# A change to a kernel

A Trainium2 kernel in raw Bass. Each change is traced through the code before it is run; then its result is given, and at the end why.

## The inputs

The reference program's inputs, by name, type and shape:

~~~text
x: float32 [32, 64, 1024]
itok_B_0_15: int32 [32]
itok_B_0_2: int32 [32]
itok_B_3_7: int32 [32]
L0_cond_weights: float32 [16, 64, 64]
L1_cond_weights: float32 [16, 64, 64]
L2_cond_W: float32 [1024, 1024]
L2_cond_lora_A: float32 [5, 1024, 32]
L2_cond_lora_B_w: float32 [1024, 32]
L3_cond_weight: float32 [8, 1024, 1024]
~~~

## The kernel

This version passes the check below. Parts that the changes do not touch are left out, as marked.

~~~python
import contextlib
import functools
import itertools
import numpy as np
import concourse.bass as bass
from concourse import mybir
F32 = mybir.dt.float32
F32R = mybir.dt.float32r
I32 = mybir.dt.int32
ALU = mybir.AluOpType
ACT = mybir.ActivationFunctionType
AX = mybir.AxisListType
P = 128
B, T, D = 32, 64, 1024
NC_, NL, R, NA = 16, 5, 32, 8
KT = D // P
PAIRS = B // 2
CH = 4
CT = B * T // CH
CB = B // CH
CP = PAIRS // CH
# ... lines 22 to 27 left out
SEL = 4
RING = 12
UNIT = 2 * D
HALF = KT // 2
# ... lines 32 to 59 left out
def build(nc, xt, indices, w0t, w1, wt, lora_a, lora_b, w3t, plan_c, eye_c, out):
    at = [1152]
    def sb(name, shape, dtype, offset=None):
        size = 4 * int(np.prod(shape[1:]))
        if offset is None:
            offset = at[0]
            at[0] += (size + 31) // 32 * 32
        return nc.alloc_sbuf_tensor_at(name, shape, dtype, offset=offset)
    xT = sb("xT", [P, KT, B * T], F32)
    aT_at = at[0]
    aT = sb("aT", [P, 2, KT, CT], F32R)
    ring_at = at[0]
    ring = sb("ring", [P, RING * UNIT], F32R)
    raw = sb("raw", [P, RAW, D], F32)
    stage_at = at[0]
    stage = sb("stage", [P, 2, D], F32)
    st_at = at[0]
    st = sb("st", [P, 2, 2, P], F32R)
    eye = sb("eye", [P, P + T], F32)
    plan = sb("plan", [1, HEAD + SLOTS], I32)
    toks = sb("toks", [1, 3, B], I32)
    cells_at = at[0]
    cells = sb("cells", [B, CELLS], F32)
    leaf_b = sb("leaf_b", [P, 2 * P], F32R)
    last_mix = sb("last_mix", [P, P], F32, offset=cells_at)
    last_row = raw[:, 0, :]
    asked = sb("asked", [B, B], I32)
    mix_tab = stage[:, 0, :]
    w1_s, w0_s = stage[:, 1, 0:D // 2], stage[:, 1, D // 2:D]
    by_parity = lambda ap: ap.rearrange("p g (c e n) -> p g c e n", e=2, n=T)
# ... lines 90 to 98 stand in the diff
    low_split = sb("low_split", [P, 2, CT], F32R, offset=b_at + 4 * CT)
    assert b_at + 4 * 3 * CT <= ring_at
    tiles_of = lambda half: slice(HALF, KT) if half == 1 else slice(0, HALF)
    cols_of = lambda half: slice(D // 2, D) if half == 1 else slice(0, D // 2)
    chunk = lambda c: slice(CT * c, CT * (c + 1))
    four = lambda ap: ap.rearrange("p (k n) -> p k n", k=HALF)
    ring_f = sb("ring_f", [P, RING * UNIT], F32, offset=ring_at)
# ... lines 106 to 112 stand in the diff
    both_of = lambda q: ring[:, 2 * UNIT * q:2 * UNIT * (q + 1)].rearrange("p (t k n) -> p t k n", t=2, k=HALF)
    kw = four(raw[:, 0:2, :].rearrange("p a n -> p (a n)"))
    stg = four(raw[:, 2:4, :].rearrange("p a n -> p (a n)"))
    b_raw = raw[:, 0, :]
    b_less = raw[:, 1, 0:CT]
    leaf_b_raw = raw[:, 1, CT:CT + 2 * P]
    a_raw = raw[:, 2:4, :].rearrange("p a n -> p (a n)")[:, 0:NL * KT * R]
    w1t, w2t, keep, b11 = out_block(2, 2), out_block(2, 3), out_block(1, 3), out_block(1, 2)
    later = w2t
    kw_flat, stg_flat = (raw[:, n:n + 2, :].rearrange("p a n -> p (a n)") for n in (0, 2))
    s1_flat = ring_f[:, (2 * w_slot(4) + 1) * UNIT:(2 * w_slot(4) + 2) * UNIT]
    flat_block = lambda src, a, half: src[a:a + 1, 2 - half:3 - half].rearrange("a b p k n -> p (a b k n)")
    diagonal_of = lambda ap: ap.rearrange("p (k m n) -> p (k m) n", k=HALF, n=P)[:, 0:HALF * HALF:HALF + 1, :]
# ... lines 126 to 131 stand in the diff
    first_unit = [as_leaf_w(ring[:, D // 2 * n:D // 2 * (n + 1)]) for n in range(4)]
    a22_r = four(ring[:, UNIT:2 * UNIT])
    quarter_r = lambda o, i: a22_r[:, 2 * (i - 1):2 * i, 2 * P * (o - 1):2 * P * o]
# ... lines 135 to 142 left out
    leaf_x_raw = {"B11": block4(1, 1), "T1": block4(1, 1), "T3": block4(1, 2), "B21": block4(2, 1), "T4": block4(2, 1),
                  "B22": block4(2, 2), "T2": block4(2, 2)}
    LEAF_UNITS = {"B11": 10, "T1": 11, "B21": 6, "T3": 7, "T2": 8, "B22": 9, "T4": 2}
    x_parts = lambda u: [ring[:, UNIT * u + D * n:UNIT * u + D * (n + 1)].rearrange("p (k n) -> p k n", k=2) for n in range(2)]
    leaf_x = {name: x_parts(u) for name, u in LEAF_UNITS.items()}
    LEAF = (("L1", "A11", "B11"), ("L5", "S1", "T1"), ("L2", "A12", "B21"), ("L6", "S2", "T2"), ("L3", "S4", "B22"),
            ("L7", "S3", "T3"), ("L4", "A22", "T4"))
# ... lines 150 to 156 left out
    ps = [nc.alloc_psum_tensor(f"ps{i}", [P, 2, 512], F32) for i in range(4)]
    ps_low = ps[2]
    l2_banks = [ps[i][:, j, :] for i in (0, 1, 3) for j in range(2)]
    NB = len(l2_banks)
    LEAF_AT = 4 * HALF
    def ps_l2(phase, j, o):
        return l2_banks[(HALF * (2 * phase + j) + o) % NB]
    ps_x, ps_y, ps_z = ([l2_banks[(LEAF_AT + 2 * n + o) % NB] for o in range(2)] for n in range(3))
    def bank_free(n):
        for name, first, count in (("c11", 0, KT), ("u3", KT, KT), ("R11", LEAF_AT, 2), ("R21", LEAF_AT + 2, 2),
                                   ("R12", LEAF_AT + 4, 2), ("c12", LEAF_AT + NB, KT)):
# ... lines 168 to 177 left out
    TAIL = (slice(768, 896), slice(896, D))
    def tail_ps(p, half):
        return (acc(p)[:, 1, 0:128], acc(1 - p)[:, 1, 0:128])[half]
# ... lines 181 to 187 stand in the diff
    for j in range(2):
        events += [(name, j, o) for name in ("P6", "P7") for o in range(HALF)]
    events += [(name, 0, o) for name, _, _ in LEAF for o in range(2)]
    for j in range(2):
        events += low_events(2 + j)
# ... lines 193 to 201 stand in the diff
    in_stg = lambda name: 16 * (IN_STG.index(name) + 1)
    sem = {}
    def s(name):
        if name not in sem:
            sem[name] = nc.alloc_semaphore(name)
        return sem[name]
    def wait_l2(eng, event):
        eng.wait_ge(s("l2"), at_event[event])
# ... lines 210 to 217 left out
    def adapter_raw(t):
        return in_two(raw[:, (t + 2) % RAW, :])
    def adapter_loaded(t, n):
# ... lines 221 to 226 stand in the diff
        return eng.value_load(plan[0:1, HEAD + slot:HEAD + slot + 1], min_val=0, max_val=2 ** WORD - 1)
    def get(word, field):
        return (word >> field[0]) & (2 ** field[1] - 1)
    def batches(word):
        return [get(word, BATCH0), get(word, BATCH1)]
    def ring_place(eng, word, field):
        return nc.s_assert_within(eng.snap(get(word, field) * (HALF * UNIT)), 0, (RING - HALF) * UNIT)
    def head(eng, i, lo, hi):
        return eng.value_load(plan[0:1, i:i + 1], min_val=lo, max_val=hi)
# ... lines 236 to 238 left out
    def end_slot(eng, n_slots):
# ... lines 240 to 242 left out
        return m, half, *(eng.value_load(plan[0:1, bass.ds(m + (HEAD - back), 1)], min_val=0, max_val=2 ** WORD - 1)
                          for back in range(2))
    def within(eng, value, lo, hi):
        return nc.s_assert_within(eng.snap(value), lo, hi)
    def out_part(row, part, rows=slice(0, T)):
        return out[bass.ds(row, 1), rows, END_COLS[part]].rearrange("a t d -> (a t) d")
    with nc.Block() as block:
        @block.sync
        def _(sp):
            block_of = lambda src, a, half: src[a:a + 1, 2 - half:3 - half].rearrange("a b p k n -> p (a b k) n")
            x_block = lambda half, c: block_of(xt, c, half)
            w_block = lambda out_half, in_half: block_of(wt, 2 - out_half, in_half)
            def load_x(n, half, c):
# ... lines 256 to 261 stand in the diff
                sp.dma_start(raw_of(w_slot(w)), w_block(out_half, in_half)).then_inc(s(f"w_in{w}"), 16)
            def load_stg(half, c):
                sp.dma_start(stg, x_block(half, c)).then_inc(s("stg"), 16)
            def load_kw(src):
                sp.dma_start(kw, src).then_inc(s("kw"), 16)
            def load_keep(c):
                sp.dma_start(keep, x_block(2, c)).then_inc(s("keep"), 16)
            for k in range(HALF):
                one = slice(k, k + 1)
                sp.dma_start(raw_of(w_slot(0))[:, one, :], w_block(1, 1)[:, one, :]).then_inc(s(f"w_in0_{k}"), 16)
                if k:
                    sp.dma_start(raw_of(x_slot(0))[:, one, :], x_block(1, 0)[:, one, :]).then_inc(s(f"x_in0_{k}"), 16)
# ... lines 274 to 276 left out
            load_x(1, 1, 1)
            sp.dma_start(a_raw, lora_a).then_inc(s("stg"), 16)
            load_x(2, 2, 0)
            sp.dma_start(b_raw, lora_b).then_inc(s("kw"), 16)
# ... lines 281 to 283 left out
            def load_later(half, c):
                sp.dma_start(later, x_block(half, c)).then_inc(s("later"), 16)
# ... lines 286 to 288 left out
            load_x(3, 2, 1)
# ... lines 290 to 292 left out
            sp.dma_start(b11, x_block(1, 0)).then_inc(s("b11"), 16)
            sp.wait_ge(s("seed"), HALF)
            sp.dma_start(t4_of(0), x_block(2, 0)).then_inc(s("B21_0"), 16)
            wait_l2(sp, ("C11", 1, 3))
            sp.dma_start(a22, w_block(2, 2)).then_inc(s("a22"), 16)
            sp.wait_ge(s("x_lo"), HALF * 6)
            load_keep(3)
            sp.wait_ge(s("w_lo"), HALF * 4)
            load_later(1, 3)
            sp.wait_ge(s("T4"), 1)
# ... lines 303 to 320 stand in the diff
                    sp.wait_ge(s("w_lo"), n * KT + (t + WBASE - RAW + 1))
                    src = w3t[bass.ds(e, 1), t * P:(t + 1) * P, :].rearrange("a p (q n) -> p (a q) n", q=2)
                    sp.dma_start(adapter_raw(t), src).then_inc(s(f"raw{t % RAW}"), 16)
            def first_adapters(k, t0):
# ... lines 325 to 331 stand in the diff
                    sp.dma_start(adapter_raw(t), src).then_inc(s(f"raw{t % RAW}"), 16)
            def store(p, word, name, summed=False):
                rows, single = batches(word), get(word, SINGLE)
                with sp.If(single < 1):
                    for h in range(2):
                        if summed:
                            sp.wait_ge(s("end_sum"), h + 1)
                        sp.dma_start(out[bass.ds(rows[h], 1), :, :].rearrange("a t d -> (a t) d"),
                                     stage[h * T:(h + 1) * T, p, :]).then_inc(s(name), 16)
                with sp.Else():
                    if summed:
                        sp.wait_ge(s("end_sum"), 2)
                    for t in range(0, T, T // 2):
                        sp.dma_start(out[bass.ds(rows[0], 1), t:t + T // 2, :].rearrange("a t d -> (a t) d"),
                                     stage[t:t + T // 2, p, :]).then_inc(s(name), 16)
            def store_last(p, rows, single):
                def store_cols(h, cols, name):
                    sp.dma_start(out[bass.ds(rows[h], 1), :, cols].rearrange("a t d -> (a t) d"),
# ... lines 350 to 379 left out
            for i in range(ENDS):
                word = step(i, word)
                if i == LOOK:
                    m, _, end_word, ahead = end_slot(sp, n_slots)
# ... lines 384 to 388 left out
            def last(p):
# ... lines 390 to 398 left out
        def _(pool):
            pool.wait_ge(s("eye"), 16)
            as_f32 = lambda ap: ap.bitcast(F32)
# ... lines 402 to 407 left out
            def slot_lo(i, word, tiles=(0, KT)):
# ... lines 409 to 411 left out
                for h in range(2):
                    pool.wait_ge(s("s_hi"), before_it + h + 1)
                    pool.tensor_tensor(x3_split(i, ks, P + h * T, T), xT[:, ks, bass.ds(which[h] * T, T)],
                                       as_f32(x3_split(i, ks, h * T, T)), ALU.subtract).then_inc(s("s_lo"), 1)
            def mixers(i, word):
# ... lines 417 to 421 left out
                for h, b in enumerate(batches(word)):
# ... lines 423 to 426 left out
                    pool.tensor_copy(st[:, i % 2, h, 0:T], as_f32(tab[:, bass.ds(c, 1), 0:T])).then_inc(s("st"), 1)
                    pool.wait_ge(s("st"), 4 * i + 2 * h + 1)
                    pool.tensor_copy(st[own, i % 2, h, T:P], as_f32(tab[own, bass.ds(c, 1), T:P])).then_inc(s("st"), 1)
# ... lines 430 to 451 left out
            pool.wait_ge(s("stg"), in_stg("B11_0"))
            pool.dma_start(stg_flat, flat_block(xt, 2, 1), accum_op=ALU.add).then_inc(s("T1"), 16)
            pool.wait_ge(s("w_in4"), 16)
            pool.dma_start(s1_flat, kw_flat, accum_op=ALU.add).then_inc(s("S1_sum"), 16)
            pool.wait_ge(s("S1_sum"), 16)
            pool.dma_start(kw_flat, flat_block(wt, 1, 2), accum_op=ALU.add).then_inc(s("S4"), 16)
            v = diagonal_of(s1_flat)
# ... lines 459 to 466 stand in the diff
            adapter_eyes(0, 0)
            word = slot_word(pool, 0)
            slot_lo(0, word, (0, HALF))
# ... lines 470 to 472 left out
            def step(i, earlier, word):
# ... lines 474 to 479 left out
                for w in ([], [earlier, word])[i] if i < 2 else [word]:
                    with pool.If(get(w, LOAD_A) > 0):
                        adapter_eyes(HALF, pool.snap(get(w, THIS)))
                    with pool.If(get(w, MORE) > 0):
                        adapter_eyes(0, pool.snap(get(w, THIS) + 1))
# ... lines 485 to 496 left out
        def _(act):
            act.dma_start(raw_of(x_slot(0))[:, 0, :], xt[0, 1, :, 0, :]).then_inc(s("x_in0_0"), 16)
            act.dma_start(eye[:, :], eye_c).then_inc(s("eye"), 16)
            act.dma_start(toks[:, :, :], indices).then_inc(s("toks"), 16)
            act.dma_start(asked[:, :], indices[:, 2, :].to_broadcast([B, B])).then_inc(s("consts"), 16)
            act.dma_start(cells[:, 0:C_SIZE], plan_c).then_inc(s("consts"), 16)
            as_f32 = lambda ap: ap.bitcast(F32)
            def w_hi(w, src, ks=slice(0, HALF)):
                act.activation(hi_of(w_slot(w))[:, ks, :], src[:, ks, :], ACT.Copy).then_inc(s("w_hi"), ks.stop - ks.start)
            def x_hi(n, src, ks=slice(0, HALF)):
                act.activation(hi_of(x_slot(n))[:, ks, :], src[:, ks, :], ACT.Copy).then_inc(s("x_hi"), ks.stop - ks.start)
            halves = (slice(0, 2), slice(2, HALF))
            def w_loaded(w):
                act.wait_ge(s(f"w_in{w}"), 16)
                for ks in halves:
                    w_hi(w, raw_of(w_slot(w)), ks)
            def x_loaded(n):
                act.wait_ge(s(f"x_in{n}"), 16)
                for ks in halves:
                    x_hi(n, raw_of(x_slot(n)), ks)
            def x_from(n, src, name, value):
                act.wait_ge(s(name), value)
                if src is not None:
# ... lines 520 to 529 stand in the diff
                    l = act.value_load(toks[0:1, 1, b:b + 1], min_val=0, max_val=NL - 1)
# ... lines 531 to 536 stand in the diff
            def low_cols(c):
                wait_l2(act, ("low", c, CP - 1))
                act.activation(low[:, :].rearrange("p (j n) -> p j n", n=P), low_parts_of(1), ACT.Copy).then_inc(s("low_cols"), 1)
# ... lines 540 to 547 stand in the diff
            def copy_out(event, phase, j, dst, name, os=range(HALF)):
                for o in os:
                    wait_l2(act, (event, j, o))
                    act.activation(dst[:, o, :], ps_l2(phase, j, o), ACT.Copy).then_inc(s(name), 1)
# ... lines 552 to 555 left out
            def seed(j, os):
                for o in os:
                    act.wait_ge(s("t1"), HALF * j + o + 1)
                    act.wait_ge(*bank_free(nth_bank(1, j, o)))
                    act.activation(ps_l2(1, j, o), out_block(2, j)[:, o, :], ACT.Copy).then_inc(s("seed"), 1)
            def leaf_w_hi(name):
                act.activation(leaf_w[name][0], leaf_w_raw(name), ACT.Copy).then_inc(s("leaf_w_hi"), 1)
# ... lines 563 to 565 left out
            def leaf_x_hi(name, before, sum_of=None):
# ... lines 567 to 571 left out
                act.activation(leaf_x[name][0], leaf_x_raw[name], ACT.Copy).then_inc(s("leaf_x_hi"), 1)
            def leaf_seed():
                for o in range(2):
                    wait_l2(act, ("L1", 0, o))
                    act.wait_ge(*bank_free(LEAF_AT + 2 + o))
                    act.activation(ps_y[o], ps_x[o], ACT.Copy).then_inc(s("leaf_seed"), 1)
            def leaf_out(event, src, dst, name):
                for o in range(2):
                    wait_l2(act, (event, 0, o))
                    act.activation(dst[:, o, :], src[o], ACT.Copy).then_inc(s(name), 1)
            def w_from(w, src, name, value):
                act.wait_ge(s(name), value)
# ... lines 584 to 589 left out
            act.activation(hi_of(w_slot(0))[:, 0, P:], raw_of(w_slot(0))[:, 0, P:], ACT.Copy).then_inc(s("w_hi_off"), 1)
            act.wait_ge(s("A11"), 1)
            act.activation(hi_of(w_slot(0))[:, 0, 0:P], raw_of(w_slot(0))[:, 0, 0:P], ACT.Copy).then_inc(s("w_hi"), 1)
# ... lines 593 to 600 left out
            act.wait_ge(s("stg"), in_stg("a"))
            act.activation(a_tab[:, :, :, 0, :].rearrange("p l k r -> p (l k) r"),
                           a_raw.rearrange("p (a r) -> p a r", r=R), ACT.Copy).then_inc(s("a_tab"), 1)
            x_loaded(2)
            act.wait_ge(s("mm"), 2)
            for e in range(2):
                rows = slice(T * e, T * (e + 1))
                act.activation(mix_tab_of(rows, e), by_parity(ps_low[rows, :, :])[:, :, :, e, :], ACT.Copy).then_inc(s("mix_tab"), 1)
            act.wait_ge(s("kw"), 16)
            act.activation(b_split[:, :], b_raw, ACT.Copy, scale=0.5).then_inc(s("b_split"), 1)
# ... lines 611 to 614 left out
            act.activation(b_diff[:, :], b_less, ACT.Copy, scale=0.5).then_inc(s("b_split"), 1)
            act.wait_ge(s("leaf_b"), 1)
            act.activation(leaf_b[:, :], leaf_b_raw, ACT.Copy, scale=0.5).then_inc(s("leaf_b"), 1)
            low_highs(0)
            act.wait_ge(s("a_tab"), 2)
            act.wait_ge(s("toks"), 16)
# ... lines 621 to 639 left out
            wait_l2(act, ("low", 1, 3))
# ... lines 641 to 654 left out
            x_from(7, keep, "T3", 2)
            u3(0, (3,))
            leaf_x_hi("B11", x_last[5])
            act.wait_ge(s("x_lo"), HALF * 8)
            u2(1, first_two)
            leaf_x_hi("T1", x_last[5], "T1")
            u2(1, last_two)
            leaf_x_hi("B21", x_last[6])
            leaf_x_hi("T3", x_last[6], "T3")
            act.wait_ge(s("T4"), 2)
            u3(1)
            leaf_x_hi("B22", x_last[7])
            leaf_seed()
            leaf_x_hi("T2", x_last[7], "T2")
            act.wait_ge(s("leaf_x"), in_leaf_x("lo T2"))
            leaf_out("L5", ps_z, out_block(2, 1)[:, 2:4, :], "R22")
            leaf_x_hi("T4", w_last[3], "T4")
# ... lines 672 to 690 stand in the diff
            wait_l2(act, ("C22", 1, 1))
            for t in range(HALF):
                adapter_hi(t, in_two(unit(KT + t, 0)), 0)
            def slot_hi(i, word, tiles=(0, KT)):
# ... lines 695 to 698 left out
                for h in range(2):
                    act.activation(x3_split(i, ks, h * T, T), xT[:, ks, bass.ds(which[h] * T, T)], ACT.Copy).then_inc(s("s_hi"), 1)
            def rows_hi(p):
                for h in range(2):
                    own = slice(h * T, (h + 1) * T)
                    act.activation(r_tile(h)[own, :], acc(p)[own, :, :].rearrange("p a n -> p (a n)"), ACT.Copy)\
                       .then_inc(s("r_hi"), 1)
            def mixed_cols(p, word):
                single = get(word, SINGLE)
# ... lines 708 to 728 left out
            act.activation(tab[:, :, 0:T], mix_tab.rearrange("p (c n) -> p c n", n=T), ACT.Copy).then_inc(s("tab_hi"), 1)
# ... lines 730 to 757 left out
            def last_rows(p, part):
                act.wait_ge(s("end_left"), part + 1)
                act.activation(last_row[:, END_COLS[part]], end_acc(p, part), ACT.Copy).then_inc(s("end_rows"), 1)
            def last(p):
# ... lines 762 to 773 left out
                act.activation(stage[:, p, END_COLS[1]], end_ps(p, 1), ACT.Copy).then_inc(s("end_out2"), 1)
                act.wait_ge(s("tail_mixed"), 2)
                act.activation(stage[:, p, TAIL[1]], tail_ps(p, 1), ACT.Copy).then_inc(s("end_out2"), 1)
# ... lines 777 to 797 left out
        def _(dve):
            as_f32 = lambda ap: ap.bitcast(F32)
            dve.wait_ge(s("x_in0_0"), 16)
            dve.tensor_copy(hi_of(x_slot(0))[:, 0, :], raw_of(x_slot(0))[:, 0, :]).then_inc(s("x_hi"), 1)
# ... lines 802 to 818 left out
            def x_lo(n, src=None, ks=slice(0, HALF)):
# ... lines 820 to 822 left out
                dve.tensor_tensor(lo_of(q)[:, ks, :], src[:, ks, :], as_f32(hi_of(q)[:, ks, :]), ALU.subtract)\
                   .then_inc(s("x_lo"), ks.stop - ks.start)
            halves = (slice(0, 2), slice(2, HALF))
# ... lines 826 to 828 left out
            def x_los(n, src=None):
                for ks in halves:
                    x_lo(n, src, ks)
            def t3(j):
                dve.wait_ge(s("keep"), 16 * (j + 1))
                if j == 0:
                    dve.wait_ge(s("stg"), in_stg("B12_0"))
                else:
                    dve.wait_ge(s("later"), 16)
                dve.tensor_tensor(keep, keep, later if j else stg, ALU.add).then_inc(s("T3"), 1)
            def t2(j):
# ... lines 840 to 842 left out
                else:
                    dve.wait_ge(s("stg"), in_stg("B11_1"))
                dve.tensor_tensor(stg, stg if j else b11, keep, ALU.add).then_inc(s("T2"), 1)
            def t4(j):
# ... lines 847 to 852 left out
                dve.tensor_tensor(t4_of(j), later if j else t4_of(0), stg, ALU.add).then_inc(s("T4"), 1)
            def leaf_w_sum(name, a, b, op):
                dve.tensor_tensor(leaf_w_raw(name), a, b, op).then_inc(s("leaf_w"), 1)
            def leaf_w_lo(name):
                dve.wait_ge(s("leaf_w_hi"), in_w_hi(name))
                hi, lo = leaf_w[name]
                dve.tensor_tensor(lo, leaf_w_raw(name), as_f32(hi), ALU.subtract).then_inc(s("leaf_w"), 1)
# ... lines 860 to 878 left out
            def leaf_x_lo(name):
                dve.wait_ge(s("leaf_x_hi"), in_x_hi(name))
                hi, lo = leaf_x[name]
                dve.tensor_tensor(lo, leaf_x_raw[name], as_f32(hi), ALU.subtract).then_inc(s("leaf_x"), 1)
            def leaf_add(event, src, other, dst, name, after=None):
                for o in range(2):
                    if after is not None:
                        dve.wait_ge(s(after[0]), after[1] + o)
                    if event is not None:
                        wait_l2(dve, (event, 0, o))
                    dve.tensor_tensor(dst[:, o, :], src[o], other[:, o, :], ALU.add).then_inc(s(name), 1)
            def tiles2(ap):
                return [ap[:, o, :] for o in range(2)]
            def s2():
                dve.wait_ge(s("w1t"), 16)
                dve.wait_ge(s("w2t"), 16)
                dve.wait_ge(s("kw"), 32)
                dve.tensor_tensor(kw, w1t, kw, ALU.subtract).then_inc(s("S2"), 1)
                dve.wait_ge(s("S2"), 1)
                dve.tensor_tensor(kw, kw, w2t, ALU.subtract).then_inc(s("S2"), 1)
            def s3():
                dve.wait_ge(s("S2"), 2)
                dve.tensor_tensor(w2t, w2t, w1t, ALU.subtract).then_inc(s("S3"), 1)
            def add_out(event, phase, j, src, dst, name, os=range(HALF)):
                for o in os:
                    wait_l2(dve, (event, j, o))
                    dve.tensor_tensor(dst[:, o, :], ps_l2(phase, j, o), src[:, o, :], ALU.subtract).then_inc(s(name), 1)
            c22 = lambda j: add_out("C22", 2, j, out_block(2, j + 2), out_block(2, j + 2), "c22")
            c12 = lambda j: add_out("C12", 2, j, out_block(1, j + 2), out_block(1, j + 2), "c12")
            def low_sum(c):
                v = low[:, :].rearrange("p (j n) -> p j n", n=P)
                dve.wait_ge(s("low_cols"), c + 1)
                dve.tensor_tensor(v, low_parts_of(0), v, ALU.add).then_inc(s("low_sum"), 1)
            def low_lows(c):
                for h, src in ((0, 0), (1, 2)):
                    dve.wait_ge(s("low_hi"), 5 * c + h + 1)
# ... lines 915 to 920 stand in the diff
            def plan_steps():
                used, done = [C_SIZE], [0]
                def cell(*shape):
# ... lines 924 to 974 left out
                first, order, last = cell(NA), cell(NA), cell(NA)
# ... lines 976 to 1062 left out
            def take(n=None):
                for _ in itertools.islice(making, n):
                    pass
# ... lines 1066 to 1072 left out
            for k in range(HALF):
# ... lines 1074 to 1080 left out
                if k == 2:
                    dve.wait_ge(s("toks"), 16)
# ... lines 1083 to 1087 left out
            dve.tensor_tensor(a_tab[:, :, :, 1, :].rearrange("p l k r -> p (l k) r"), a_raw.rearrange("p (a r) -> p a r", r=R),
                              as_f32(a_tab[:, :, :, 0, :].rearrange("p l k r -> p (l k) r")), ALU.subtract).then_inc(s("a_tab"), 1)
            x_los(2)
            dve.wait_ge(s("a_tab"), 2)
            for b, l in enumerate(loras):
                dve.tensor_copy(a_sel[:, b // 2, :, b % 2, :, :].rearrange("p k t r -> p k (t r)"),
                                as_f32(a_tab[:, bass.ds(l, 1), :, :, :].rearrange("p l k t r -> p (l k) (t r)")))\
                   .then_inc(s("a_sel0"), 1)
            w_los(1, raw_of(w_slot(1)))
            dve.wait_ge(s("kw"), 16)
            dve.tensor_tensor(b_less, b_raw[:, cols_of(1)], b_raw[:, cols_of(2)], ALU.subtract).then_inc(s("b_less"), 1)
            dve.tensor_tensor(leaf_b_raw, b_raw[:, 0:2 * P], b_raw[:, 2 * P:4 * P], ALU.subtract).then_inc(s("leaf_b"), 1)
# ... lines 1100 to 1102 left out
            for n, (v, src) in enumerate(((b_split, b_raw), (b_diff, b_less))):
                if n:
                    dve.wait_ge(s("b_split"), 3)
                dve.scalar_tensor_tensor(v[3 * R:, :], src[3 * R:, :], 0.5, as_f32(v[3 * R:, :]),
                                         ALU.mult, ALU.subtract).then_inc(s("b_split"), 1)
            low_lows(0)
            dve.wait_ge(s("leaf_b"), 2)
            dve.scalar_tensor_tensor(leaf_b[3 * R:, :], leaf_b_raw[3 * R:, :], 0.5, as_f32(leaf_b[3 * R:, :]),
                                     ALU.mult, ALU.subtract).then_inc(s("leaf_b"), 1)
# ... lines 1112 to 1137 left out
            leaf_x_sum("T1", block4(1, 2), block4(1, 1), ALU.subtract, "lo B11")
            leaf_x_sum("T3", block4(2, 2), block4(1, 2), ALU.subtract, "T1")
            leaf_x_lo("T1")
            mix_twice()
            take(3)
            leaf_x_lo("B21")
            leaf_x_lo("T3")
            take(3)
            leaf_x_lo("B22")
            leaf_x_sum("T2", block4(2, 2), block4(1, 1), ALU.subtract, "lo B22")
            leaf_x_sum("T4", block4(2, 1), block4(2, 2), ALU.subtract, "T2")
            leaf_x_lo("T2")
            v11, v21, v12, v22 = (out_block(2, 2 + j)[:, 2 * q:2 * q + 2, :] for j in range(2) for q in range(2))
            r11, r21, r12, r22 = (out_block(2, j)[:, 2 * q:2 * q + 2, :] for j in range(2) for q in range(2))
            leaf_add(None, tiles2(r22), v22, r22, "V22", ("R22", 1))
            leaf_x_lo("T4")
            leaf_add("L2", ps_x, v11, r11, "R11", ("u3", 1))
            x_los(8, stg)
            w_los(4, raw_of(w_slot(4)))
# ... lines 1157 to 1176 stand in the diff
                    dve.wait_ge(s("w_hi"), n * KT + (WBASE + t + 1))
                    dve.tensor_tensor(in_two(unit_of(t, 1)), adapter_raw(t), as_f32(in_two(unit_of(t, 0))), ALU.subtract)\
                       .then_inc(s("w_lo"), 1)
# ... lines 1180 to 1183 left out
            dve.tensor_tensor(tab[:, :, T:P], mix_tab.rearrange("p (c n) -> p c n", n=T), as_f32(tab[:, :, 0:T]), ALU.subtract)\
               .then_inc(s("tab_lo"), 1)
            n_slots = head(dve, N_SLOTS, SURE, SLOTS)
            def rows_lo(p, r_hi):
                for h in range(2):
                    own, other = slice(h * T, (h + 1) * T), slice((1 - h) * T, (2 - h) * T)
                    dve.wait_ge(s("r_hi"), r_hi + h + 1)
                    dve.tensor_tensor(r_tile(h)[other, :], acc(p)[own, :, :].rearrange("p a n -> p (a n)"),
                                      as_f32(r_tile(h)[own, :]), ALU.subtract).then_inc(s("r_lo"), 1)
            def mixed_sum(p, word, cols, name):
                single = get(word, SINGLE)
# ... lines 1195 to 1223 left out
            def last(p):
# ... lines 1225 to 1232 left out
            for i in range(ENDS):
                earlier, word = step(i, earlier, word)
                if i == LOOK:
                    m, half, _, ahead = end_slot(dve, n_slots)
# ... lines 1237 to 1247 left out
        def _(pe):
# ... lines 1249 to 1257 left out
            def leaf(nth, dst, start, ready=None, extra=()):
# ... lines 1259 to 1262 left out
                for o in range(2):
                    if ready is not None:
                        pe.wait_ge(*ready(o))
                    for k in range(2):
# ... lines 1267 to 1269 left out
                        last = pe.matmul(dst[o], w_lo[:, k, cs], x_hi[:, k, :], start=False, stop=k == 1 and not extra,
                                         skip_group_check=True)
                    if extra:
                        lhs, col, j = extra
                        last = delta(lhs, col + P * o, j, dst[o])
                    last.then_inc(s("l2"), 1)
            def main(w, n, dst, o, start, stop, ks=range(HALF)):
                whole_wait = o == 0
                qw, qx = w_slot(w), x_slot(n)
                for k in ks:
                    if whole_wait:
                        pe.wait_ge(s("w_lo"), HALF * w + (k // 2 + 1) * 2)
                        pe.wait_ge(s("x_lo"), HALF * n + (k // 2 + 1) * 2)
                    cs = slice(P * o, P * (o + 1))
                    pe.matmul(dst, hi_of(qw)[:, k, cs], hi_of(qx)[:, k, :], start=start and k == 0, stop=False, skip_group_check=True)
                    pe.matmul(dst, hi_of(qw)[:, k, cs], lo_of(qx)[:, k, :], start=False, stop=False, skip_group_check=True)
                    last = pe.matmul(dst, lo_of(qw)[:, k, cs], hi_of(qx)[:, k, :], start=False, stop=stop and k == HALF - 1,
                                     skip_group_check=True)
                return last
            def product(w, n, phase, j, start, stop, ready, os=range(HALF)):
                for o in os:
# ... lines 1291 to 1294 left out
                    main(w, n, ps_l2(phase, j, o), o, start, stop).then_inc(s("l2"), 1)
            def low_rank(c, upper, lower):
                if c:
                    pe.wait_ge(s("low_sum"), c)
                else:
                    pe.wait_ge(s("mix_tab"), 2)
                pe.wait_ge(s("x_lo"), HALF * (max(upper, lower) + 1))
                for j in range(CP):
                    pair = CP * c + j
                    pe.wait_ge(s("a_sel" if c else "a_sel0"), 2 * (pair + 1 - (CP if c else 0)))
                    for k in range(KT):
                        x = both_of(x_slot(upper if k >= HALF else lower))
                        last = pe.matmul(ps_low[:, j // 2, 2 * P * (j % 2):2 * P * (j % 2 + 1)],
# ... lines 1308 to 1316 stand in the diff
                    pe.wait_ge(s("leaf_b"), 3)
            def delta(lhs, col, j, dst, stop=True):
                return pe.matmul(dst, lhs[:, col:col + P], low_split[:, j, :], start=False, stop=stop, skip_group_check=True)
            def delta1(j, phase, o):
                return delta(b_split, D // 2 + P * o, j, ps_l2(phase, j, o)).then_inc(s("l2"), 1)
            def delta2(j, phase, o, stop=True):
                return delta(b_split, P * o, j, ps_l2(phase, j, o), stop).then_inc(s("l2"), 1)
            w, x = (hi_of(w_slot(0)), lo_of(w_slot(0))), (hi_of(x_slot(0)), lo_of(x_slot(0)))
            for k in range(HALF):
                for a, b in ((0, 0), (0, 1), (1, 0)):
# ... lines 1327 to 1330 left out
                    elif high:
                        pe.wait_ge(s("w_hi"), k + 1)
                        pe.wait_ge(s("x_hi"), k + 1)
                    elif b:
                        pe.wait_ge(s("x_lo"), k + 1)
                    else:
                        pe.wait_ge(s("w_lo"), k + 1)
                    for o in (1, 2, 3, 0) if high and k == 0 else range(HALF):
                        if high and k == 0 and o == 0:
                            pe.wait_ge(s("w_hi"), 1)
                        last = pe.matmul(ps_l2(0, 0, o), w[a][:, k, P * o:P * (o + 1)], x[b][:, k, :],
                                         start=high and k == 0, stop=k == HALF - 1 and a == 1, skip_group_check=True)
                        if k == HALF - 1 and a:
                            last.then_inc(s("l2"), 1)
            pe.wait_ge(s("w01i"), 2)
            for c in range(0, NC_ // 2, 2):
                two = slice(T * c, T * (c + 2))
                for g in range(2):
                    rows = slice(g * T, (g + 1) * T)
                    last = pe.matmul(ps_low[:, g, two], w0_s[rows, two], w1_s[rows, two], start=True, stop=True)
            last.then_inc(s("mm"), 2)
            product(0, 1, 0, 1, True, True, None, (0, 1))
            for j in range(2):
                low_rank(j, j, 2 + j)
                for o in range(HALF):
                    pe.wait_ge(s("t1"), HALF * j + o + 1)
                    main(1, 2 + j, ps_l2(0, j, o), o, False, False)
# ... lines 1358 to 1367 left out
            leaf(0, ps_x, True, lambda o: bank_free(LEAF_AT + o))
            leaf(1, ps_z, True, lambda o: bank_free(LEAF_AT + 4 + o), (b_split, 2 * P, 1))
            leaf(2, ps_x, False, lambda o: (s("leaf_seed"), o + 1), (b_split, 0, 0))
            leaf(3, ps_y, False, lambda o: (s("leaf_seed"), o + 1))
            leaf(4, ps_z, False, lambda o: (s("R22"), o + 1), (leaf_b, 0, 1))
            leaf(5, ps_y, False, lambda o: (s("U2"), o + 1))
            leaf(6, ps_y, False, lambda o: (s("U3"), o + 1), (b_split, 2 * P, 0))
            for j in range(2):
# ... lines 1376 to 1383 stand in the diff
                low_ready(2 + j)
                delta2(j, 2, 0)
                main(*p5, False, False, (2, 3))
                for o in range(1, HALF):
# ... lines 1388 to 1394 stand in the diff
            def slot_record(i):
                return record(slot_word(pe, i))
            def record(word):
                return (pe.snap(get(word, THIS) * KT), [ring_place(pe, word, f) for f in (PLACE_A, PLACE_B)],
                        get(word, SINGLE))
            def products(i, mine, passes, tiles):
                count8, offs, _ = mine
                for k in range(*tiles):
# ... lines 1403 to 1406 left out
                    for j, (start, part) in enumerate(passes):
# ... lines 1408 to 1410 left out
                        for n in range(2):
                            last = pe.matmul(acc(i)[:, n, :], x3_split(i, k, start, P),
# ... lines 1413 to 1415 left out
                    last.then_inc(s("steps"), 1)
# ... lines 1417 to 1424 left out
            def mix(p, single, st_count=None, lo_count=None):
                def mixed(h, dst, start, stop):
# ... lines 1427 to 1429 left out
                    for n in range(2):
                        last = pe.matmul(dst[:, n, :], st[:, p, h, :], r_tile(h)[:, 512 * n:512 * (n + 1)],
# ... lines 1432 to 1470 left out
            def slot_tail(i, earlier, mine):
                if i:
                    if i > 1:
                        pe.wait_ge(s("staged"), 2 * (i - 1))
                    else:
                        pe.wait_ge(s("low_sum"), CH)
                    mix((i - 1) % 2, earlier, 4 * i, 2 * i)
                slot_part(i, mine, True)
            def end_products(p, passes, part, tiles=(0, KT)):
                count8, offs, _ = end_record
                cols = END_COLS[part]
                for k in range(*tiles):
# ... lines 1483 to 1485 left out
                    for j, (start, split) in enumerate(passes):
                        last = pe.matmul(end_acc(p, part), x3_split(p, k, start, P),
                                         ring[:, bass.ds(off + (split * D + cols.start), cols.stop - cols.start)],
                                         start=(k == 0 and j == 0), stop=(k == KT - 1 and j == len(passes) - 1))
                if tiles[1] == KT:
                    last.then_inc(s("end_left"), 1)
# ... lines 1492 to 1569 left out
~~~

## The check

Each version is built for the chip and then run in the instruction-level simulator with its race detector on. The run must end, and the outputs must be finite and agree with the reference within bounds. A version can fail by a data race, a semaphore race, a deadlock, NaN or inf, wrong values, a read of memory that it has not written, or a refusal by the build. The simulator fills memory that was never written with NaN and refuses most reads of bytes that still belong to an earlier tile. The race detector takes semaphore waits and drains, with what follows from them, as order. Queue order serves between TensorE's matmuls and transposes, except in the row-tile case below; on another engine it does not order a compute instruction's write after an earlier compute instruction's read, whatever the distance. It also counts as data races, when nothing orders them, two engines on one PSUM bank and 32-partition quadrant, reads included; two matmuls from different row tiles of one tiling mode into one bank and quadrant; and two Pool instructions in which different Q7 cores both read or both write the same 16 partitions, the cores being counted from each operand's start partition. A wait on an engine's compute instruction covers its earlier compute instructions. Most reads of SBUF or PSUM bytes last written under another tensor's name are refused, padding included.

## Change 1, to the kernel above

~~~diff
--- before.py
+++ after.py
@@ -90,9 +90,12 @@
     mix_tab_of = lambda rows, e: by_parity(mix_tab[rows, :].rearrange("p (g n) -> p g n", g=2))[:, :, :, e, :]
     b_split = sb("b_split", [P, D], F32R, offset=stage_at + 4 * D)
     low = sb("low", [P, CT], F32, offset=st_at)
+    low_whole = sb("low_whole", [P, 2, P], F32R, offset=st_at)
     a_tab = sb("a_tab", [P, NL, KT, 2, R], F32R, offset=aT_at)
     sel_at = aT_at + 4 * NL * KT * 2 * R
     a_sel = sb("a_sel", [P, SEL, KT, 2, 2, R], F32R, offset=sel_at)
+    a_tab_f = sb("a_tab_f", [P, NL, KT, R], F32, offset=aT_at)
+    a_sel_f = sb("a_sel_f", [P, B // 2, KT, R], F32, offset=sel_at)
     leaf_sel = sb("leaf_sel", [P, 6, 2, 2 * P], F32R, offset=sel_at)
     b_at = aT_at + 4 * (NL * KT * 2 * R + SEL * KT * 4 * R)
     b_diff = sb("b_diff", [P, CT], F32R, offset=b_at)
@@ -106,7 +109,7 @@
     def out_block(half, c):
         return xT[:, tiles_of(half), chunk(c)]
     w_slot = lambda w: (1, 0, 2, 1, 2, 1)[w]
-    x_slot = lambda n: (3, 4, 5, 3, 4, 5, 3, 4, 5, 3, 4, 4, 5, 3)[n]
+    x_slot = lambda n: (3, 4, 5, 3, 4, 5, 3, 4, 5, 3, 4, 3)[n]
     hi_of = lambda q: four(ring[:, 2 * UNIT * q:2 * UNIT * q + UNIT])
     lo_of = lambda q: four(ring[:, 2 * UNIT * q + UNIT:2 * UNIT * (q + 1)])
     raw_of = lambda q: four(ring_f[:, 2 * UNIT * q + UNIT:2 * UNIT * (q + 1)])
@@ -126,6 +129,7 @@
     eye4 = eye[:, 0:P].unsqueeze(1).to_broadcast([P, HALF, P])
     t4_of = lambda j: out_block(2, j)
     x9_raw = raw_of(1)
+    b12_raw = (raw_of(4), raw_of(5))
     a22 = raw_of(0)
     quarter = lambda o, i: a22[:, 2 * (i - 1):2 * i, 2 * P * (o - 1):2 * P * o]
     as_leaf_w = lambda ap: ap.rearrange("p (k n) -> p k n", k=2)
@@ -181,7 +185,8 @@
     def end_ps(p, part):
         return (acc(1 - p)[:, 0, :], acc(p)[:, 0, 0:256])[part]
     events = []
-    low_events = lambda c: [("low", c, n) for n in range(CP)]
+    GROUP = P // R
+    low_events = lambda c: [("low", c, n) for n in range(CP if c < 2 else CB // GROUP)]
     events += [("P1", 0, o) for o in range(HALF)] + [("P1", 1, 0), ("P1", 1, 1)] + low_events(0)
     events += [("C11", 0, o) for o in range(HALF)] + [("P1", 1, 2), ("P1", 1, 3)] + low_events(1)
     events += [("C11", 1, o) for o in range(HALF)]
@@ -193,9 +198,11 @@
         events += [(name, j, o) for name in ("C22", "C12") for o in range(HALF)]
     at_event = {e: n + 1 for n, e in enumerate(events)}
     x_last = [("low", 0, 3), ("low", 1, 3), ("C11", 0, 3), ("C11", 1, 3), ("P6", 0, 3), ("P7", 0, 3), ("P6", 1, 3), ("P7", 1, 3),
-              ("C22", 0, 1), ("C12", 0, 3), ("low", 2, 3), ("C22", 1, 1), ("low", 3, 3), ("C12", 1, 3)]
-    x_before = lambda n: {8: ("L5", 0, 1), 9: ("L7", 0, 1), 10: ("L3", 0, 1), 11: x_last[10], 12: x_last[8],
-                          13: x_last[9]}.get(n) or x_last[n - 3]
+              ("C22", 0, 1), ("C12", 0, 3), ("C22", 1, 1), ("C12", 1, 3)]
+    x_before = lambda n: {8: ("L5", 0, 1), 9: ("L7", 0, 1), 10: ("low", 2, 1), 11: x_last[9]}.get(n) or x_last[n - 3]
+    b12_before = (("L3", 0, 1), x_last[8])
+    LOW_HI, LOW_LO = (5, 10, 18, 26), (2, 4, 8, 12)
+    split_free = lambda j: ("L4" if j == 0 else "L3", 0, 1)
     w_last = [("P1", 1, 3), ("C11", 1, 3), ("P6", 1, 3), ("P7", 1, 3), ("C22", 1, 1), ("C12", 1, 3)]
     w_before = lambda w: max(v for v in range(w) if w_slot(v) == w_slot(w))
     IN_STG = ("a", "B12_0", "B11_1", "B11_0", "B11_1 again")
@@ -221,6 +228,10 @@
         return s(f"raw{t % RAW}"), n * 32 + 16 * (t // RAW + 1)
     def low_parts_of(part):
         return ps_low[:, :, :].rearrange("p a (j t n) -> p (a j) t n", t=2, n=P)[:, :, part, :]
+    def in_groups(ap):
+        return ap.rearrange("p (g n) -> p g n", n=T)
+    def of_group(ap, i):
+        return ap.rearrange("p (g i n) -> p g i n", i=GROUP, n=T)[:, :, i, :]
     def of_batch(ap, h):
         return ap.rearrange("p (j h n) -> p j h n", h=2, n=T)[:, :, h, :]
     def slot_word(eng, slot):
@@ -256,6 +267,9 @@
                 if n >= 3:
                     wait_l2(sp, x_before(n))
                 sp.dma_start(raw_of(x_slot(n)), x_block(half, c)).then_inc(s(f"x_in{n}"), 16)
+            def load_b12(j):
+                wait_l2(sp, b12_before[j])
+                sp.dma_start(b12_raw[j], x_block(1, 2 + j)).then_inc(s(f"b12_{j}"), 16)
             def load_w(w, out_half, in_half):
                 if w >= 3:
                     wait_l2(sp, w_last[w_before(w)])
@@ -303,18 +317,21 @@
             load_stg(1, 1)
             sp.wait_ge(s("T3"), 2)
             load_later(2, 1)
+            sp.wait_ge(s("a_sel0"), 2 * CP)
+            sp.wait_ge(s("a_sel"), 2 * CP)
+            sp.dma_start(a_tab_f.rearrange("p l k r -> p (l k r)"), lora_a).then_inc(s("a_tab_f"), 16)
             sp.wait_ge(s("T4"), 2)
             sp.wait_ge(s("x_lo"), HALF * 7)
             load_stg(1, 0)
             load_w(4, 1, 1)
             wait_l2(sp, w_last[3])
             sp.dma_start(x9_raw, x_block(2, 2)).then_inc(s("x_in9"), 16)
-            load_x(10, 1, 2)
+            load_b12(0)
             sp.wait_ge(s("x_lo"), HALF * 9)
             load_stg(1, 1)
             sp.wait_ge(s("w_lo"), HALF * 6)
             load_kw(x_block(2, 3))
-            load_x(12, 1, 3)
+            load_b12(1)
             def load_adapter(n, t0):
                 e = sp.value_load(plan[0:1, bass.ds(n + ADAPTER, 1)], min_val=0, max_val=NA - 1)
                 for t in range(t0, t0 + HALF):
@@ -325,7 +342,8 @@
                 e = head(sp, ADAPTER + k, 0, NA - 1)
                 for t in range(t0, t0 + HALF):
                     if k == 0 and t < RAW:
-                        sp.wait_ge(s("x_lo"), HALF * (12 if t < 2 else 14))
+                        sp.wait_ge(s("x_lo"), HALF * (11 if t < 2 else 12))
+                        wait_l2(sp, ("low", 3, 1))
                     else:
                         sp.wait_ge(s("w_lo"), KT * k + t + WBASE - RAW + 1)
                     src = w3t[bass.ds(e, 1), t * P:(t + 1) * P, :].rearrange("a p (q n) -> p (a q) n", q=2)
@@ -459,8 +477,10 @@
             pool.tensor_tensor(v, v, eye4, ALU.add).then_inc(s("S1"), 1)
             pool.wait_ge(s("stg"), in_stg("B11_1 again"))
             pool.dma_start(stg_flat, flat_block(xt, 3, 1), accum_op=ALU.add).then_inc(s("T1"), 16)
-            pool.wait_ge(s("low_lo"), 2 * CH)
-            pool.wait_ge(s("low_hi"), 5 * CH)
+            wait_l2(pool, split_free(0))
+            pool.memset(low_split[R:2 * R, :, :].bitcast(F32), 0.0).then_inc(s("low_zero"), 1)
+            pool.wait_ge(s("low_lo"), LOW_LO[-1])
+            pool.wait_ge(s("low_hi"), LOW_HI[-1])
             pool.memset(st[:, :, :, :].bitcast(F32), 0.0).then_inc(s("zeroed"), 1)
             pool.wait_ge(s("plan"), 1)
             pool.memset(last_mix[:, :], 0.0).then_inc(s("zeroed"), 1)
@@ -520,10 +540,8 @@
                     wait_l2(act, x_before(n))
                 for ks in halves:
                     x_hi(n, raw_of(x_slot(n)) if src is None else src, ks)
-            def select(pair, leaf=None):
-                if leaf:
-                    wait_l2(act, leaf)
-                elif pair >= SEL:
+            def select(pair):
+                if pair >= SEL:
                     wait_l2(act, ("low", (pair - SEL) // CP, (pair - SEL) % CP))
                 for h in range(2):
                     b = 2 * pair + h
@@ -531,6 +549,19 @@
                     act.activation(a_sel[:, pair % SEL, :, h, :, :].rearrange("p k t r -> p k (t r)"),
                                    as_f32(a_tab[:, bass.ds(l, 1), :, :, :].rearrange("p l k t r -> p (l k) (t r)")),
                                    ACT.Copy).then_inc(s("a_sel"), 1)
+            def select_f(b):
+                l = act.value_load(toks[0:1, 1, b:b + 1], min_val=0, max_val=NL - 1)
+                act.activation(a_sel_f[:, b - B // 2, :, :].rearrange("p k r -> p (k r)"),
+                               a_tab_f[:, bass.ds(l, 1), :, :].rearrange("p l k r -> p (l k r)"), ACT.Copy).then_inc(s("a_sel"), 1)
+            def low_out_whole(c):
+                j = c % 2
+                wait_l2(act, ("low", c, 1))
+                act.activation(low_whole[:, 0, :], ps_low[:, j, 0:P], ACT.Copy).then_inc(s("low_cols"), 1)
+                wait_l2(act, split_free(j))
+                for dst in (0, 3):
+                    for i in range(GROUP):
+                        act.activation(of_group(low_split[R * dst:R * (dst + 1), j, :], i),
+                                       in_groups(ps_low[R * i:R * (i + 1), j, 0:P]), ACT.Copy).then_inc(s("low_hi"), 1)
             def low_out(c):
                 low_cols(c)
                 low_highs(c)
@@ -540,8 +571,6 @@
             def low_highs(c):
                 j = c % 2
                 act.wait_ge(s("low_sum"), c + 1)
-                if c >= 2:
-                    wait_l2(act, ("L4" if j == 0 else "L3", 0, 1))
                 for h, src, dst, n in ((0, 0, 0, 2), (1, 2, 2, 1), (1, 2, 0, 2), (0, 0, 3, 1), (1, 2, 3, 1)):
                     act.activation(of_batch(low_split[R * dst:R * (dst + n), j, :], h),
                                    of_batch(low[R * src:R * (src + n), :], h), ACT.Copy).then_inc(s("low_hi"), 1)
@@ -672,19 +701,19 @@
             x_from(8, stg, "T1", 16)
             leaf_out("L6", ps_y, out_block(2, 1)[:, 0:2, :], "U2")
             w_from(4, None, "S1", 1)
-            for pair in range(8, 12):
-                select(pair, ("L6", 0, 1))
+            act.wait_ge(s("a_tab_f"), 16)
+            wait_l2(act, ("L6", 0, 1))
+            for b in range(B // 2, B // 2 + CB):
+                select_f(b)
             x_from(9, x9_raw, "x_in9", 16)
-            x_loaded(10)
             wait_l2(act, ("L4", 0, 1))
             w_from(5, kw, "S4", 16)
-            low_out(2)
-            x_from(11, stg, "T1", 32)
-            for pair in range(12, 16):
-                select(pair)
-            x_loaded(12)
-            x_from(13, kw, "kw", 48)
-            low_out(3)
+            low_out_whole(2)
+            x_from(10, stg, "T1", 32)
+            for b in range(B // 2 + CB, B):
+                select_f(b)
+            x_from(11, kw, "kw", 48)
+            low_out_whole(3)
             def adapter_hi(t, dst, count8):
                 act.wait_ge(s("a_eye"), count8 + (t + 1))
                 act.activation(dst, adapter_raw(t), ACT.Copy).then_inc(s("w_hi"), 1)
@@ -915,6 +944,16 @@
                     rows = slice(R * src, R * (src + 1))
                     dve.tensor_tensor(of_batch(low_split[2 * R:3 * R, c % 2, :], h), of_batch(low[rows, :], h),
                                       as_f32(of_batch(low_split[rows, c % 2, :], h)), ALU.subtract).then_inc(s("low_lo"), 1)
+            def low_parts_whole(c):
+                j = c % 2
+                dve.wait_ge(s("low_cols"), c + 1)
+                dve.tensor_tensor(low_whole[:, 1, :], ps_low[:, j, 0:P], as_f32(low_whole[:, 0, :]), ALU.subtract)\
+                   .then_inc(s("low_sum"), 1)
+                wait_l2(dve, split_free(j))
+                dve.wait_ge(s("low_sum"), c + 1)
+                for i in range(GROUP):
+                    dve.tensor_copy(of_group(low_split[2 * R:3 * R, j, :], i),
+                                    in_groups(as_f32(low_whole[R * i:R * (i + 1), 1, :]))).then_inc(s("low_lo"), 1)
             def low_parts(c):
                 low_sum(c)
                 low_lows(c)
@@ -1157,20 +1196,18 @@
             leaf_add("L7", ps_y, r22, r22, "U3", ("V22", 1))
             leaf_add(None, tiles2(r12), v12, r12, "V12", ("U2", 1))
             x_los(9, x9_raw)
-            x_los(10)
             leaf_add("L4", ps_y, v21, r21, "R21")
+            leaf_add("L3", ps_z, r12, r12, "R12", ("V12", 1))
+            take(2)
+            low_parts_whole(2)
             dve.wait_ge(s("x_lo"), HALF * 10)
             w_los(5, kw)
-            leaf_add("L3", ps_z, r12, r12, "R12", ("V12", 1))
-            low_parts(2)
-            take(2)
             c22(0)
-            x_los(11, stg)
+            x_los(10, stg)
             take()
-            x_los(12)
             c12(0)
-            x_los(13, kw)
-            low_parts(3)
+            x_los(11, kw)
+            low_parts_whole(3)
             c22(1)
             def adapter_lo(tiles, n, unit_of):
                 for t in range(*tiles):
@@ -1308,9 +1345,25 @@
                                          a_sel[:, pair % SEL, k, :, :, :].rearrange("p h t r -> p (h t r)"),
                                          x[:, :, k % HALF, P * j:P * (j + 1)], start=(k == 0), stop=(k == KT - 1))
                     last.then_inc(s("l2"), 1)
+            def low_rank_whole(c):
+                j = c % 2
+                halves = ((x9_raw, "x_in9", 16), (kw, "kw", 48))[j], (b12_raw[j], f"b12_{j}", 16)
+                for _, name, value in halves:
+                    pe.wait_ge(s(name), value)
+                for g in range(CB // GROUP):
+                    pe.wait_ge(s("a_sel"), 2 * CP + CB * j + GROUP * (g + 1))
+                    for k in range(KT):
+                        for i in range(GROUP):
+                            b = GROUP * g + i
+                            last = pe.matmul(ps_low[R * i:R * (i + 1), j, T * g:T * (g + 1)], a_sel_f[:, CB * j + b, k, :],
+                                             halves[k // HALF][0][:, k % HALF, T * b:T * (b + 1)], start=(k == 0),
+                                             stop=(k == KT - 1), tile_position=(0, R * i), skip_group_check=True)
+                    last.then_inc(s("l2"), 1)
             def low_ready(c):
-                pe.wait_ge(s("low_lo"), 2 * (c + 1))
-                pe.wait_ge(s("low_hi"), 5 * (c + 1))
+                pe.wait_ge(s("low_lo"), LOW_LO[c])
+                pe.wait_ge(s("low_hi"), LOW_HI[c])
+                if c >= 2:
+                    pe.wait_ge(s("low_zero"), 1)
                 if c in (0, 2):
                     pe.wait_ge(s("b_split"), 4 if c else 3)
                 if c == 0:
@@ -1376,8 +1429,8 @@
                 for o in range(HALF):
                     place_free(2, j, o)
                     if o == 2:
-                        low_rank(2 + j, 10 + 2 * j, 9 + 4 * j)
-                    p5 = (4, 8 + 3 * j, ps_l2(2, j, o), o)
+                        low_rank_whole(2 + j)
+                    p5 = (4, 8 + 2 * j, ps_l2(2, j, o), o)
                     if o < HALF - 1:
                         main(*p5, True, False)
                 main(*p5, True, False, (0, 1))
@@ -1388,7 +1441,7 @@
                     delta2(j, 2, o)
                 for o in range(HALF):
                     pe.wait_ge(s("c22"), HALF * j + o + 1)
-                    last = main(5, 9 + 4 * j, ps_l2(2, j, o), o, False, False)
+                    last = main(5, 9 + 2 * j, ps_l2(2, j, o), o, False, False)
                     if j == 1:
                         last.then_inc(s("steps"), 1)
                     delta(b_diff, P * o, j, ps_l2(2, j, o)).then_inc(s("l2"), 1)
~~~

### Trace

1. Hunks in order.
- New names: `low_whole` (at `st_at`, over `low` and `st`), `a_tab_f` (at `aT_at`, over `a_tab`), `a_sel_f` (at `sel_at`, over `a_sel`, `leaf_sel`).
- `x_slot` shortened to 12 entries; `b12_raw` = raw halves of slots 4 and 5.
- `low_events`: 2 events for c ≥ 2; `x_last`, `x_before`, `b12_before`, `LOW_HI`, `LOW_LO`, `split_free`.
- Views `in_groups`, `of_group`.
- SP: `load_b12` replaces `load_x(10)`, `load_x(12)`; DMA into `a_tab_f`; `first_adapters` waits changed.
- Pool: memset of `low_split[R:2R]`, semaphore `low_zero`.
- ACT: `select_f`, `low_out_whole`; `x_loaded(10)`, `x_loaded(12)` removed; x renumbered.
- DVE: `low_parts_whole`; tail reordered; `x_los(10)`, `x_los(12)` of the old numbering removed.
- PE: `low_rank_whole` (fp32, column tiles into `ps_low`), `low_ready`, new x indices.

2. Sizes. CT = 512, CB = 8, CP = 4, GROUP = 4. `a_tab_f`: 5·8·32·4 = 5120 B, inside `a_tab` (10240 B). `a_sel_f`: 16·8·32·4 = 16384 B, equal to `a_sel` (4·8·128·4). `low_whole`: 1024 B inside `low`. No new space.

3. Counts. `a_sel`: 8 from pairs 4 to 7, then 8 + 8; PE waits 8 + 8j + 4(g+1) = 12, 16, 20, 24. `low_hi`: 5, 10, then 8 each: 18, 26. `low_lo`: 2, 4, 8, 12. `low_cols` and `low_sum` get one per chunk. `x_lo`: x10 reaches 44, x11 reaches 48, matching `HALF * (11 if t < 2 else 12)`. All agree.

4. `a_tab_f` DMA over `a_tab`: the last readers are the DVE copies (`a_sel0` 8) and ACT selects (`a_sel` 8), both waited on by SP. `select_f` waits `a_tab_f` 16. Ordered both ways.

5. `a_sel_f` over `leaf_sel` (6·2·256·4 = 12288 B). First batch writes bytes 0 to 8191 after `("L6", 0, 1)`; the old code wrote all 16384 B after the same wait, so no `leaf_sel` reader follows L6 in passing code. The second batch, bytes 8192 to 16383, follows ACT's wait on L4 and touches no slot PE reads for j = 0. Closed by `wait_l2(act, ("L6", 0, 1))`.

6. PSUM `ps_low`, PE groups. g = 0 and g = 1 share bank j, quadrant i, columns 0–63 and 64–127. The Trainium skill, "PSUM — Partial Sum Buffer", states that `first_mm` clears bits, not data, over bank × written quadrants; g = 0 has finished by then and each i has its own quadrant. Column tiles of one row tile may share a bank. Readers wait `("low", c, 1)`.

7. Does ACT collide with DVE on `ps_low[:, j]`? ACT's `low_out_whole`: read A0 (all quadrants) increments `low_cols`; then `wait_l2(act, split_free(j))`; then eight reads `ps_low[R*i:R*(i+1), j, 0:P]`. DVE's `low_parts_whole`: waits `low_cols` c+1, reads `ps_low[:, j, 0:P]` on all four quadrants, increments `low_sum`. For c = 2, `split_free(0)` is `("L4", 0, 1)`, an event before `("low", 2, 1)`, already met. ACT has no wait on `low_sum` in `low_out_whole` (the old `low_highs` had `act.wait_ge(s("low_sum"), c + 1)` and read SBUF `low`). DVE has no wait on `low_hi`. So after A0, ACT's eight reads and DVE's subtraction both touch bank j of `ps[2]`, same quadrants, with no semaphore between them. The same skill page says a ScalarE read with a VectorE read on one bank × quadrant collides, and the check counts it as a data race, reads included. This fault follows from the printed lines for c = 2 and again for c = 3.

8. Is anything met earlier? Pool memset: `low_split[32:64]` after L4; the last PE readers of `low_split` j = 0 (L4's delta) and j = 1 (L3) precede that on PE. Earlier ACT writes are covered through `low_ready` and PE's wait. The start partition 32 with 32 partitions is a single Pool instruction; the next printed Pool instruction (memset of `st`) writes other bytes from partition 0, after waits on `low_lo` 12. Cores counted from start partition: core 0 writes partitions 32–47 in the first, core 2 in the second; the waits on ACT and DVE counts do not include `low_zero`. This is a possible second race, met only after `low_lo` 12, later than step 7.

9. PE reads of raw fp32. `x9_raw` is read through `raw_of(1)` under `ring_f`, written by DMA under `ring_f`, waited with `x_in9` 16. Is it overwritten meanwhile? `w_los(5, kw)` writes `lo_of(w_slot(5))` = slot 1's upper unit, the same bytes. In the new order it follows `low_parts_whole(2)`, whose `low_cols` 3 wait follows ACT's wait on `("low", 2, 1)`. Closed. `w_hi(5)` writes only the hi unit.

10. `b12_raw[0]` = slot 4 upper unit, loaded after L3 as before; overwritten by `x_los(10)` as `lo_of(4)`, after `x_before(10)` = `("low", 2, 1)` on ACT and after DVE's `low_cols` wait. `b12_raw[1]` = slot 5 upper unit, `lo` of x8, loaded after `("C22", 0, 1)`. `main(*p5, False, False, (2, 3))` reads x8 before `delta2(j, 2, 1)`, which is that event. `kw` for j = 1: PE waits `kw` 48; adapter loads into `raw` wait `("low", 3, 1)`. Each closes on a printed wait.

11. Deadlock. PE low 2 needs `a_sel` 16, which ACT issues before `x_from(9)`; `b12_0` needs L3. ACT `w_from(5)` precedes `low_out_whole(2)` and waits S4, as before. DVE reaches `low_parts_whole(2)` after `x_los(8)`, `w_los(4)`, R21, R12, which PE needs before low 2. PE's `low_ready(2)` needs `low_zero` after T1's second accumulate, which waits on SP's `load_stg(1, 1)` after `x_lo` 36: reachable. For j = 1, `place_free` needs `c12(0)`, which DVE runs before `low_parts_whole(3)`. No cycle appears; `place_free` itself is left out.

12. `low_whole` over `low`: ACT's write follows `("low", 2, 1)`, which follows PE's `low_ready(1)` wait on `low_lo` 4. For c = 3, ACT rewrites `low_whole[:, 0]` after low 3, which follows `low_ready(2)` (`low_lo` 8). DVE's copies wait `low_sum` c+1. Ordered.

13. Legality. fp32 matmuls with K = 128, M = 32, output start partition 32i matching `tile_position=(0, R*i)`, as the Trainium skill, "TensorE: Matmul & The Clock Gate", requires. The DVE subtraction has one PSUM input. Copies move between 32-aligned quadrants. Values: `b_split` rows 96–127 hold the low part; rows 32–63 zero, with hi at 0, lo at 64, hi at 96; the `0.5` scale in `b_split` is matched against row blocks whose content is left out, so the value sum is not decided here.

14. Weighing. The unordered ACT and DVE reads of `ps_low` bank 0 in chunk 2 (step 7) exist on every schedule and come before the Pool pair of step 8 and before any output comparison. The forecast is a data race, a PSUM bank conflict between `low_out_whole(2)` and `low_parts_whole(2)`.

Verdict before the run: it fails with a data race (chance of passing: 4 in 100).

### Result

The version failed with a data race.

~~~text
PsumBankConflict: PSUM bank conflict (core 0): DVE READ(ps2) and the earlier Activation READ(ps2) both use PSUM bank 4, partitions 0-31, and nothing orders them: the earlier instruction is Activation instruction #141 and engine DVE is only synchronized with Activation instructions through #136.
Prior Instruction I-7262 : ACT Activation out=[dt.float32r@low_split_71_set+98304:[[1024, 32], [256, 2], [1, 64]]] in=[dt.float32@ps2_set:[[1024, 32], [1, 128]], 0, 1, 0] func=ActivationFunctionType.Copy  update:S[low_hi]++1
Current Instruction I-11512 : DVE TensorTensor wait:S[low_cols]>=3 out=[dt.float32r@low_whole_64_set+128:[[256, 128], [1, 128]]] in=[dt.float32@ps2_set:[[1024, 128], [1, 128]], dt.float32@low_whole_64_set:[[256, 128], [1, 128]]] op=AluOpType.subtract  update:S[low_sum]++1
~~~

## Trying a fix

Step 7 found it. The prior read, Activation #141, is the first `dst = 3` copy into `low_split` (98304 = 96 · 1024); DVE's `low_cols` wait for 3 covers Activation only through #136. The reads need order in both chunks: restoring the `low_sum` wait in `low_out_whole` supplies it.

~~~diff
--- before.py
+++ after.py
@@ -558,4 +558,5 @@
                 wait_l2(act, ("low", c, 1))
                 act.activation(low_whole[:, 0, :], ps_low[:, j, 0:P], ACT.Copy).then_inc(s("low_cols"), 1)
+                act.wait_ge(s("low_sum"), c + 1)
                 wait_l2(act, split_free(j))
                 for dst in (0, 3):
~~~

DVE's subtraction follows `low_cols` and ACT's eight copies now follow `low_sum`, in chunks 2 and 3. DVE increments `low_sum` before its own `split_free` wait and needs nothing that ACT issues later in the printed lines, so no cycle appears. Step 8's Pool pair is ordered: `low_lo` 12 follows low 3, which follows PE's `low_zero` wait. Left-out `take` steps and values never yet compared remain the risk. Chance of passing: 80 in 100.

The patched version passed the check.

The run confirms that one `low_sum` wait in `low_out_whole` clears the reported conflict and hides no second fault; the patched version was not run on a chip. The patch cures both chunks, though no run tested chunk 3 alone. It gives up the overlap of ACT's eight copies with DVE's subtraction. DVE could instead wait for `LOW_HI[c]` on `low_hi` before subtracting, which no run tested.

## Why change 1 failed

The rule is in the check's description and in the Trainium skill, "PSUM — Partial Sum Buffer": two engines on one bank and quadrant collide, reads included. In the passing kernel `low_highs` read SBUF `low`, so ACT's only read of `ps_low` in a chunk preceded DVE's.

A chip would be harmed when the reads overlap (not run): that page reports `PSUM_COLLISION` and wrong data for colliding readers.

The trace in hindsight. Step 7 decided it and named the reported pair and chunk. The repeat for c = 3 follows from the code; it was not run alone.

Step 8's "possible second race" between the two Pool memsets stands unchanged in the patched version and was not reported. The `low_lo` 12 wait covers it: that count follows `("low", 3, 1)`, which PE issues after `low_ready(2)` waited on `low_zero`. So "do not include `low_zero`" holds only directly.

The patched version settles step 13's open value question for the simulator. Step 5 leaned on the old wait, since the readers of `leaf_sel` are left out. Step 11 rested on the left-out `place_free`. Its claim that PE needs R12 before low 2 is not borne out by the printed bank order: `ps_l2(2, 0, 0)` to `ps_l2(2, 0, 2)` fall on `ps_x` and `ps_y[0]`, while R12 reads `ps_z`. No deadlock follows from that.

To carry over. When a change makes ScalarE or VectorE read a PSUM tile directly where it used to read an SBUF copy, list every access to that bank and quadrant by each engine. Check that each of the new reads is ordered, before or after, against each access by the other engine. A wait that covers only the first read is enough only where the later reads wait in turn for the other engine, as they do in the patched version.
